# A change to a kernel

A Trainium2 kernel in raw Bass. Each change is traced through the code before it is run; then its result is given, and at the end why.

## The inputs

The reference program's inputs, by name, type and shape:

~~~text
L0_attn_x: float32 [4, 1024, 256]
L0_attn_Wc_down: float32 [256, 128]
L0_attn_Wq_up: float32 [128, 256]
L0_attn_Wkv_up: float32 [128, 32]
L0_attn_Wc_proj: float32 [256, 256]
L0_ffn_centroids: float32 [8, 256]
L0_ffn_ln_g: float32 [8, 256]
L0_ffn_ln_b: float32 [8, 256]
L0_ffn_W1: float32 [8, 256, 1024]
L0_ffn_b1: float32 [8, 1024]
L0_ffn_W2: float32 [8, 1024, 256]
L0_ffn_b2: float32 [8, 256]
~~~

## The kernel

This version passes the check below. Parts that the changes do not touch are left out, as marked.

~~~python
from contextlib import ExitStack
import concourse.bass as bass
import concourse.mybir as mybir
F32 = mybir.dt.float32
BF16 = mybir.dt.bfloat16
I32 = mybir.dt.int32
U32 = mybir.dt.uint32
ALU = mybir.AluOpType
ACT = mybir.ActivationFunctionType
AX = mybir.AxisListType.X
ds = bass.ds
P = 128
B, T, D = 4, 1024, 256
NTOK = B * T
NT = NTOK // P
TB = T // P
NH, HD = 16, 16
LAT = D // 2
GH = 4
NG = NH // GH
NQ = 512
QC = T // NQ
DC = D // P
EPS = 1e-5
SCALE = 1.0 / HD ** 0.5
LOWEST = -3.0e38
E, F = 8, 1024
FC = F // P
NPAR = 2 * DC + FC
NS = NT + E - 1
QPART = (0, 0, 0, 1, 1, 2)
KPART = (0, 1, 2, 0, 1, 0)
NR = len(QPART) * HD
KR = NR + 3
NB = B * NG
LATE = E - 2
QT = 4
RX = 4
OBT = 8
STEPS = [(c, j, max(0, j - c * (NQ // P)) * P) for c in range(QC) for j in range((c + 1) * (NQ // P))]
DIAG = [s for s, (c, j, off) in enumerate(STEPS) if j >= c * (NQ // P)]
LAST = len(STEPS) - 1
C0 = NQ // P - 1
PER = [max(1, NQ // (NQ - off) // 2 * 2) if NQ - off <= NQ // 2 else 1 for _, _, off in STEPS]
UNITS = [[tuple(range(h, h + per)) for h in range(0, GH, per)] for per in PER]
UNIT_AT = [sum(len(u) for u in UNITS[:s]) for s in range(len(STEPS) + 1)]
NU = UNIT_AT[-1]
RB = 4
RING = 4
STB = 3
SUMS = {0: (10,), 1: (11,), 3: (0,), 4: (1, 2), 5: (3,), 7: (4,), 8: (5,), 9: (6,), 10: (7,), 11: (8, 9)}
def unit_of(bank, s):
    w = NQ - STEPS[s][2]
    return bank[:, 0:PER[s] * w].rearrange("p (h q) -> p h q", h=PER[s])
BW = NQ // P
MS = GH * BW
def max_units(c):
    rows = [(h, i) for h in range(GH) for i in range(c * BW, (c + 1) * BW)]
    whole = [(h, i, k, NQ, (k + 1) * BW == i + 1) for h, i in rows for k in range((i + 1) // BW)]
    rests = [(h, i, (i + 1) // BW, (i + 1) % BW * P, True) for h, i in rows if (i + 1) % BW]
    pairs = []
    while rests:
        one = rests.pop(0)
        mate = next(k for k, two in enumerate(rests) if two[3] == NQ - one[3])
        pairs.append([one, rests.pop(mate)])
    return [[m] for m in whole] + pairs
SETS = [max_units(c) for c in range(QC)]
MAXES = SETS[0] + SETS[1]
NM = len(MAXES)
SET_FIRST = [0, len(SETS[0])]
SET_LAST = [len(SETS[0]) - 1, NM - 1]
M_STEPS = 4
FIRST = ("k", "q00", "q01", "q10", "q11")
PIECES = {"q00": (0, 2), "q01": (0, 6), "k": (1, 3), "q10": (2, 2), "q11": (2, 6)}
ORDER = list(PIECES)
VALUES_AT = (1, 8)
KEPT = 2 * QC * HD
KEYS_AT = (1, 9)
def piece_no(b, name):
    return (b - 1) * len(ORDER) + ORDER.index(name)
def rows_of(name):
    return 2 * QC * HD if name == "k" else P
LEAD = 38
EARLY = 20
MIDDLE = 45
MLAT = 5
FIRST_MLAT = (4, 5)
def schedule():
# ... lines 89 to 94 left out
    def reached(x):
        if x < c0:
            return EARLY + x * (MIDDLE - EARLY) / c0
        return MIDDLE + (x - c0) * (c1 + LEAD - MIDDLE) / (c1 - c0) if x < c1 else x + LEAD
# ... lines 99 to 105 left out
    for b in range(1, B):
# ... lines 107 to 109 left out
        marks.append((reached(cols[NU * (NG * (b - 1) + g) + UNIT_AT[s]]) + 0.2, ("values", b, None)))
    marks.sort(key=lambda m: m[0])
    events = [e for _, e in marks]
    at = [sum(v < reached(x) for v, _ in marks) for x in cols]
    return events, at
EVENTS, EVENT_AT = schedule()
TURN_AT = 3
CAST_BY_SCALAR = [EVENTS.index(("piece", 1, name)) for name in ("q00", "q01")]
LATE_AT = 4
PARTS_AT = 7
DONE = []
# ... lines 121 to 125 left out
DONE_AT = [DONE.index(event) + 1 for event in range(len(EVENTS))]
def beyond(t, start):
    return not isinstance(t, int) or t > start
def inside(t, end):
    return not isinstance(t, int) or t < end
def past(eng, sem, n):
    if beyond(n, 0):
        eng.wait_ge(sem, n)
def alone(eng, spare):
    eng.sem_inc(spare, 1)
def build(nc, x, Wc_down, Wq_up, Wkv_up, Wc_proj, centroids, ln_g, ln_b, W1, b1, W2, b2, out):
    nc.disable_value_cache = True
    with ExitStack() as ctx:
        sb = lambda name, shape, dt=F32: ctx.enter_context(nc.sbuf_tensor(name, shape, dt))
        sem = lambda name: ctx.enter_context(nc.semaphore(name))
        x1_rows = nc.dram_tensor("x1_rows", (NTOK, D), F32, kind="Internal").ap()
# ... lines 142 to 145 left out
        IDX = sb("IDX", [P, NS], I32)
        EX = sb("EX", [P, NS], I32)
# ... lines 148 to 152 left out
        Y = sb("Y", [P, NT * D])
        LT = sb("LT", [P, NTOK])
        LX = sb("LX", [P, NT, E])
# ... lines 156 to 159 left out
        PT = sb("PT", [P, NPAR, E])
# ... lines 161 to 163 left out
        G = thirds[0:E, 0:NPAR * P]
# ... lines 165 to 174 left out
def load_w2(sp, W2s, w2_v, w2_in, e):
    sp.dma_start(W2s[:, e, :].rearrange("p (c d) -> p c d", c=FC), w2_v[e]).then_inc(w2_in, 16)
def gather_first(pool, Y, x1_rows, IDX, first_x, t):
    pool.indirect_dma_start(out=Y[:, t * D:(t + 1) * D], out_offset=None, in_=x1_rows[:, :],
                            in_offset=bass.IndirectOffsetOnAxis(ap=IDX[:, t:t + 1], axis=0),
                            bounds_check=NTOK - 1, oob_is_err=False).then_inc(first_x[t], 16)
def rows_in(LT, k):
    return LT[:, k * QT * D:(k + 1) * QT * D].rearrange("p (i d) -> p i d", d=D)
def attention(nc, eps, eps2, spare, xv, Wc_down, Wq_up, Wkv_up, Wc_proj, centroids, ident, identb, Y, W1s, w1_v, w1_in,
              W2s, w2_v, w2_in, LT, LX, Wpx, xr_in, x1_rows, causal, thirds, lg, G, params, masks, IDX, EX, PT):
    below, ones, ints, intp = masks
    with ExitStack() as ctx:
        sb = lambda name, shape, dt=F32: ctx.enter_context(nc.sbuf_tensor(name, shape, dt))
        sem = lambda name: ctx.enter_context(nc.semaphore(name))
        psum = lambda name, shape, dt=F32: ctx.enter_context(nc.psum_tensor(name, shape, dt))
# ... lines 190 to 192 left out
        Q = W2s[:, 0:4, :].rearrange("p e f -> p (e f)").bitcast(BF16)\
            .rearrange("p (g c h q) -> p g c h q", g=NG, c=QC, h=GH)
        room_kv = sb("room_kv", [P, 4 * NQ])
        K = [room_kv[:, k * T // 2:(k + 1) * T // 2].bitcast(BF16) for k in range(2)]
        V = [room_kv[:, T + k * 2 * TB * HD:T + (k + 1) * 2 * TB * HD].rearrange("p (j d u) -> p j d u", j=TB, u=2)
# ... lines 198 to 202 left out
        MP = [sb(f"MP{k}", [P, QC + 1, MS]) for k in range(2)]
        mx = sb("mx", [P, MS])
        mr = sb("mr", [P, 2, MS])
        NMX = [sb(f"NMX{c}", [P, 3, MS], BF16) for c in range(QC)]
        MT = [sb(f"MT{c}", [3 * MS, P], BF16) for c in range(QC)]
# ... lines 208 to 216 left out
        def parts(name):
            if name == "k":
                return [t[:, :] for t in (K1, K2, K3)]
            c = int(name[-1])
            return [t[:, int(name[1]), c * NQ:(c + 1) * NQ] for t in (T1, T2, T3)]
        def weights(name):
            half = 2 * int(name[1])
            return WqT[:, half:half + 2, :, :].rearrange("p g d h -> p (g d h)")
        def piece(pe, b, name, bank):
            if name == "k":
                for c in range(QC):
                    last = pe.matmul(bank[2 * c * HD:2 * (c + 1) * HD, :], Wkv[:, :],
                                     LT[:, b * T + c * NQ:b * T + (c + 1) * NQ], start=True, stop=True)
                return last
            c = int(name[-1])
            return pe.matmul(bank, weights(name), LT[:, b * T + c * NQ:b * T + (c + 1) * NQ], start=True, stop=True)
        def send_keys(sp, b, part):
            for r in range(len(KPART)):
                for c in range(QC):
                    if KPART[r] == part:
                        sp.dma_start(K[b % 2][r * HD:(r + 1) * HD, c * NQ:(c + 1) * NQ],
                                     (K1, K2, K3)[part][2 * c * HD:(2 * c + 1) * HD, :]).then_inc(k_in, 16)
        def send_queries(sp, g, part):
            half, quarter = divmod(g, 2)
            rows = slice(quarter * GH * HD, (quarter + 1) * GH * HD)
            for r in range(len(QPART)):
                for c in range(QC):
                    if QPART[r] == part:
                        sp.dma_start(Q[r * HD:(r + 1) * HD, g, c, :, :].rearrange("d h q -> d (h q)"),
                                     (T1, T2, T3)[part][rows, half, c * NQ:(c + 1) * NQ]).then_inc(q_in[g], 16)
        bank = psum("bank", [P, 8, NQ])
        W = QT * D
        X = Y
        XN = [W1s[:, 0, (2 + k) * F:(3 + k) * F].rearrange("p (i d) -> p i d", i=QT) for k in range(2)]
        XT = [W1s[:, c, e * F:(e + 1) * F].rearrange("p (c t) -> p c t", c=DC) for c, e in ((1, 2), (1, 3), (0, 5), (0, 1), (1, 1))]
        Wd = W1s[:, 0, 4 * F:4 * F + DC * LAT].rearrange("p (c n) -> p c n", c=DC)
        LC = W1s[:, 0, 4 * F + D:4 * F + D + NQ]
        Cn = W1s[0:E, 0, 4 * F + D + NQ:5 * F]
        SD = sb("SD", [P, NT])
        CT = sb("CT", [P, DC, 2 * HD])
        fold = sb("fold", [P, 2, E])
        cm = sb("cm", [P, 2 * DC])
        st = [sb(f"x_st{k}", [P, QT, 6]) for k in range(3)]
        mv = [sb(f"x_mv{k}", [P, QT, 2]) for k in range(3)]
        rs = [sb(f"x_rs{k}", [P, QT]) for k in range(3)]
        root_eps = sb("root_eps", [P, 1])
        left = [R1] + [W1s[:, 1, 4 * F + k * NQ:4 * F + (k + 1) * NQ] for k in range(len(FIRST) - 1)]
        xtp = [bank[:, DC * k:DC * (k + 1), :] for k in range(2)]
        ltp = [bank[:, 4, :]] * (NT // QT - 2) + [bank[:, 0, :], bank[:, 3, :]]
# ... lines 266 to 289 left out
        first1 = sem("first1")
        first_left = sem("first_left")
        first2 = sem("first2")
        first3 = sem("first3")
        HT = QT - 1
        def x_of(t, i):
            return X[:, t * W + i * D:t * W + (i + 1) * D]
        def normalise(eng, t, i):
            return eng.tensor_scalar(XN[t % 2][:, i, :], x_of(t, i), mv[t % 3][:, i, 0:1], rs[t % 3][:, i:i + 1],
                                     ALU.subtract, ALU.mult)
        def spot(name):
            i = FIRST.index(name)
            return i, room[i % 2][0:rows_of(name), :], left[i][0:rows_of(name), :]
        def norm_sync(sp):
            for t in range(N1):
                sp.dma_start(X[:, t * W:(t + 1) * W].rearrange("p (i d) -> p i d", d=D),
                             xv[:, t * QT:(t + 1) * QT, :]).then_inc(x_in[t], 16)
                if t == 1:
                    sp.dma_start(Wd[:, :, :], Wc_down.rearrange("(c p) n -> p c n", p=P)).then_inc(w_in, 16)
                    sp.dma_start(Wq[:, :], Wq_up[:, :]).then_inc(w_in, 16)
                    sp.dma_start(Wkv[:, :], Wkv_up[:, :]).then_inc(w_in, 16)
                    sp.dma_start(Cn, centroids[:, :]).then_inc(c_in, 16)
            def made(name, part):
                sp.wait_ge((first1, first2, first3)[part], FIRST.index(name) + 1)
            sp.wait_ge(ones_set, 6)
            for part in range(3):
                made("k", part)
                send_keys(sp, 0, part)
                made("q01", part)
                send_queries(sp, 0, part)
        def norm_gpsimd(pool):
            pool.memset(ident[:, :], 0.0).then_inc(masks_made, 1)
            pool.memset(identb[:, :], 0.0).then_inc(masks_made, 1)
            pool.memset(causal[:, :], 0.0).then_inc(masks_made, 1)
            pool.wait_ge(masks_made, 3)
            for m in (ident, identb):
                pool.affine_select(out=m[:, :], in_=m[:, :], compare_op=ALU.not_equal, fill=1.0, base=0,
                                   pattern=[[-1, P]], channel_multiplier=1).then_inc(masks_made, 1)
            m = causal[:, NQ - P:NQ]
            pool.affine_select(out=m, in_=m, compare_op=ALU.is_ge, fill=LOWEST, base=0,
                               pattern=[[-1, P]], channel_multiplier=1).then_inc(masks_made, 1)
            pool.memset(CT[:, :, :], 0.0).then_inc(folds, 1)
            pool.wait_ge(masks_made, 6)
            for h in range(2):
                pool.tensor_tensor(fold[:, h, :], ident[:, 64 * h:64 * h + E], ident[:, 64 * h + 32:64 * h + 32 + E],
                                   ALU.add).then_inc(folds, 1)
            def third(name):
                i, _, rest = spot(name)
                pool.wait_ge(first2, i + 1)
                pool.tensor_tensor(parts(name)[2], rest, parts(name)[1], ALU.subtract).then_inc(first3, 1)
            def part(t):
                pool.wait_ge(rstd, t + 1)
                past(pool, xt_ready, t - 1)
                for i in range(HT, QT):
                    normalise(pool, t, i).then_inc(xn_pool, 1)
            part(0)
            part(1)
            pool.wait_ge(w_in, 48)
            pool.tensor_copy(WqT[:, :, :, :], Wq[:, :].rearrange("p (g h d) -> p g d h", g=NG, h=GH))\
                .then_inc(wq_turned, 1)
            for k in range(2):
                pool.memset(K[k][:, :], 1.0).then_inc(ones_set, 1)
            for k in range(2):
                pool.memset(V[k][:, :, :, :], 1.0).then_inc(ones_set, 1)
                pool.memset(MP[k][:, :, :], LOWEST).then_inc(ones_set, 1)
            part(2)
            part(3)
            third("k")
            third("q00")
            part(4)
            third("q01")
            for t in range(5, N1):
                part(t)
            third("q10")
            third("q11")
        def x_logits(dve, b):
            dve.wait_ge(lx_folded, b + 1)
            tiles = slice(b * TB, (b + 1) * TB)
            dve.tensor_tensor(LX[:, tiles, :].rearrange("p (h i) e -> p h i e", h=2),
                              lxp[b][:, 0:TB * E].rearrange("p (i h e) -> p h i e", i=QT, h=2),
                              SD[:, tiles].rearrange("p (h i) -> p h i", h=2).unsqueeze(3)
                              .broadcast_to([P, 2, QT, E]), ALU.mult).then_inc(lx_done, 1)
        def norm_vector(dve):
            dve.memset(eps[:, :], EPS).then_inc(eps_set, 1)
            dve.memset(eps2[:, :], EPS * EPS)
            def statistics(t, k):
                dve.wait_ge(x_in[t], 16)
                for i in range(QT):
                    last = dve.bn_stats(st[k][:, i, :], x_of(t, i))
                last.then_inc(stats, 1)
                dve.wait_ge(stats, t + 1)
                past(dve, xn_dve, HT * (t - 2))
                past(dve, xn_pool, (QT - HT) * (t - 2))
                for i in range(QT):
                    last = dve.bn_aggr(mv[k][:, i, :], st[k][:, i, :])
                last.then_inc(aggr, 1)
            def inverse(t, k):
                dve.wait_ge(sd_ready, t + 1)
                past(dve, xn_pool, (QT - HT) * (t - 2))
                dve.reciprocal(rs[k][:, :], SD[:, t * QT:(t + 1) * QT]).then_inc(rstd, 1)
            def centre():
                dve.wait_ge(c_in, 16)
                dve.tensor_reduce(cm[0:E, 0:1], Cn, AX, ALU.add).then_inc(c_step, 1)
                dve.wait_ge(c_step, 1)
                dve.tensor_scalar(cm[0:E, 1:2], cm[0:E, 0:1], -1.0 / D, None, ALU.mult).then_inc(c_step, 1)
                dve.wait_ge(c_step, 2)
                dve.tensor_scalar(Cn, Cn, cm[0:E, 1:2], None, ALU.add).then_inc(c_step, 1)
            def remainder(name):
                i, bank, rest = spot(name)
                dve.wait_ge(first1, i + 1)
                dve.tensor_tensor(rest, bank, parts(name)[0], ALU.subtract).then_inc(first_left, 1)
                if name == "k":
                    dve.tensor_copy(R1[KEPT:2 * KEPT, :], bank).then_inc(v_copied, 1)
            def norm(t):
                dve.wait_ge(rstd, t + 1)
                past(dve, xt_ready, t - 1)
                for i in range(HT):
                    normalise(dve, t, i).then_inc(xn_dve, 1)
# ... lines 408 to 420 left out
            remainder("k")
            remainder("q00")
            statistics(4, 1)
            remainder("q01")
            inverse(4, 1)
            norm(4)
# ... lines 427 to 439 left out
        def down(pe, t):
            pe.wait_ge(xt_copied, t + 1)
            past(pe, lt_copied, t)
            for c in range(DC):
                mm = pe.matmul(ltp[t], Wd[:, c, :], XT[t % 5][:, c, :], start=c == 0, stop=c == DC - 1)
            mm.then_inc(lt_ready, 1)
        def x_parts(pe, b):
            pe.wait_ge(c_copied, 1)
            if 0 < b < B - 1:
                pe.wait_ge(lx_done, b)
            for h in range(2):
                for c in range(DC):
                    at = 32 * (2 * h + c)
                    mm = pe.matmul(lxp[b][at:at + 32, :], CT[:, c, :], XT[(2 * b + h) % 5][:, c, :], start=True, stop=True)
            mm.then_inc(lx_ready, 1)
        def x_fold(pe, b):
            pe.wait_ge(folds, 3)
            pe.wait_ge(lx_copied, b + 1)
            for i in range(QT):
                mm = pe.matmul(lxp[b][:, 2 * E * i:2 * E * (i + 1)], LC[:, i * P:(i + 1) * P],
                               fold[:, :, :].rearrange("p h e -> p (h e)"), start=True, stop=True)
            mm.then_inc(lx_folded, 1)
        def norm_tensor(pe):
            pe.wait_ge(masks_made, 6)
            for _ in range(3):
                pe.matmul(room[0][:, :], ident[:, :], causal[:, :], start=True, stop=True)
            pe.wait_ge(w_in, 48)
            def turn(t):
                past(pe, xt_copied, t - 1)
                for i in range(QT):
                    if i < HT:
                        pe.wait_ge(xn_dve, HT * t + i + 1)
                    else:
                        pe.wait_ge(xn_pool, (QT - HT) * t + i - HT + 1)
                    for c in range(DC):
                        last = pe.transpose(xtp[t % 2][:, c, i * P:(i + 1) * P], XN[t % 2][:, i, c * P:(c + 1) * P],
                                            ident[:, :])
                last.then_inc(xt_ready, 1)
            def first(name):
                i, bank, _ = spot(name)
                pe.wait_ge(wq_turned, 1)
                pe.wait_ge(lt_copied, QC)
                past(pe, first_left, i - 1)
                if i == FIRST.index("k") + 2:
                    pe.wait_ge(v_copied, 1)
                piece(pe, 0, name, bank).then_inc(first_ready, 1)
            def c_turn():
                pe.wait_ge(c_step, 3)
                for c in range(DC):
                    last = pe.transpose(lxp[0][:, c * E:(c + 1) * E], Cn[:, c * P:(c + 1) * P], ident[0:E, 0:E])
                last.then_inc(c_turned, 1)
            turn(0)
            turn(1)
            down(pe, 0)
            down(pe, 1)
            turn(2)
            first("k")
            first("q00")
            c_turn()
            down(pe, 2)
            turn(3)
            first("q01")
            down(pe, 3)
            x_parts(pe, 0)
            turn(4)
            first("q10")
            x_fold(pe, 0)
            down(pe, 4)
            turn(5)
            first("q11")
            x_parts(pe, 1)
            down(pe, 5)
            turn(6)
            x_fold(pe, 1)
            turn(7)
        def norm_scalar(act):
            act.wait_ge(eps_set, 1)
            act.activation(root_eps[:, :], eps[:, :], ACT.Sqrt)
            def root(t, k):
                act.wait_ge(aggr, t + 1)
                act.activation(SD[:, t * QT:(t + 1) * QT], mv[k][:, :, 1], ACT.Sqrt, bias=eps[:, :]).then_inc(sd_ready, 1)
            def x_copy(b):
                act.wait_ge(lx_ready, b + 1)
                act.activation(LC, lxp[b], ACT.Copy).then_inc(lx_copied, 1)
            def latent(t, k):
                act.wait_ge(lt_ready, t + 1)
                act.activation(LT[:, t * (QT * P):(t + 1) * (QT * P)], ltp[t], ACT.Copy).then_inc(lt_copied, 1)
            def second(name):
                i, _, rest = spot(name)
                act.wait_ge(first_left, i + 1)
                act.activation(parts(name)[1], rest, ACT.Copy).then_inc(first2, 1)
            def turned(t):
                act.wait_ge(xt_ready, t + 1)
                act.activation(XT[t % 5][:, :, :], xtp[t % 2][:, :, :], ACT.Copy).then_inc(xt_copied, 1)
            def c_copy():
                act.wait_ge(folds, 1)
                act.wait_ge(c_turned, 1)
                act.activation(CT[:, :, 0:E], lxp[0][:, 0:DC * E].rearrange("p (c e) -> p c e", c=DC),
                               ACT.Copy).then_inc(c_copied, 1)
            def first(name):
                i, bank, _ = spot(name)
                act.wait_ge(first_ready, i + 1)
                act.activation(parts(name)[0], bank, ACT.Copy).then_inc(first1, 1)
# ... lines 543 to 551 left out
            first("k")
            first("q00")
            second("k")
            latent(2, 0)
            second("q00")
            c_copy()
            turned(3)
            root(4, 1)
            first("q01")
            second("q01")
            latent(3, 1)
            x_copy(0)
# ... lines 564 to 580 left out
        PR = [W2s[:, 4 + k, :].rearrange("p (h q) -> p h q", h=GH) for k in range(RB - 1)]
        late = [W1s[:, c, LATE * F:E * F].rearrange("p (h q) -> p h q", h=GH) for c in range(DC)]
        PR.append(late[0])
        OS, DEN = [late[1][:, c, :] for c in range(QC)], [late[1][:, QC + c, :] for c in range(QC)]
        RC = [sb(f"RC{c}", [P, 2 * GH * NQ // P]) for c in range(QC)]
        den_rows = nc.dram_tensor("den_rows", (QC, 2 * GH, NQ), F32, kind="Internal").ap()
        YT = Y[:, :].rearrange("p (c t) -> p c t", c=DC)
        ST = [bank[:, k, :] for k in range(STB)]
        OB = bank[:, STB, :]
        ring = [bank[:, k, :] for k in (6, 7, 5, 4)]
        ring_ready = sem("ring_ready")
# ... lines 592 to 612 left out
        NQD = NT // QT
        rows = [rows_in(LT, k) for k in range(RX)]
        YC = Y[:, :].rearrange("p (c t) -> p c t", c=DC)
# ... lines 616 to 629 left out
        ROOT = 5
        SOON = 4
        CHOSEN = (4 * QT, 6 * QT, NT)
        par_in = sem("par_in")
        made = sem("made")
        x1_out = [sem(f"x1_out{k}") for k in range(RX)]
        TE = NT + 1
        used = [0]
        def carve(*shape):
            size = 1
            for k in shape:
                size *= k
            at = used[0]
            used[0] += size
            assert used[0] <= 4 * NQ
            flat = room_kv[:, at:at + size]
            if len(shape) == 2:
                return flat.rearrange("p (a b) -> p a b", a=shape[0])
            return flat
# ... lines 649 to 651 left out
        part = carve(1)
        backward = carve(NT // 2).bitcast(BF16)
        keep = carve(E, TE)
        OH = carve(E * TE // 2).bitcast(BF16).rearrange("p (e t) -> p e t", e=E)
# ... lines 656 to 671 left out
        NQT = NT // OBT
        counts_q = Y[:, 0:OBT * P // 2].bitcast(BF16).rearrange("p (q t) -> p q t", t=OBT)
        counts_a = Y[:, NQ:NQ + OBT * NS // 2].bitcast(BF16).rearrange("p (a t) -> p a t", t=OBT)
        TQ = Y[:, 2 * NQ:2 * NQ + NT * P // 2].bitcast(BF16).rearrange("p (q t) -> p q t", t=NT)
        TA = Y[:, 6 * NQ:6 * NQ + NT * 3 * NS // 2].bitcast(BF16).rearrange("p (k a t) -> p k a t", k=3, t=NT)
# ... lines 677 to 687 left out
        def over(ap, shape, axis):
            return ap.unsqueeze(axis).broadcast_to(shape)
        def half_of(t):
            first = QT if t % 2 == 0 else 0
            return bank[:, first:first + QT, :]
        def pj(n):
            return half_of(n // QT)[:, n % QT, :]
# ... lines 695 to 714 left out
        MADE = 15
        def route_masks(pool):
            pool.memset(below[:, :], 1.0).then_inc(made, 1)
            pool.memset(ones[:, :], 1.0).then_inc(made, 1)
            pool.iota(ints[:, :], pattern=[[1, P]], base=0, channel_multiplier=0).then_inc(made, 1)
            pool.iota(intp[:, :], pattern=[[0, 1]], base=0, channel_multiplier=1).then_inc(made, 1)
            pool.wait_ge(made, 4)
            pool.affine_select(out=below[:, :], in_=below[:, :], compare_op=ALU.is_gt, fill=0.0, base=0,
                               pattern=[[1, P]], channel_multiplier=-1).then_inc(made, 1)
            pool.wait_ge(pj_ready, 2 * QT)
            pool.tensor_copy(counts_q, over(ints[:, :], [P, P, OBT], 2)).then_inc(made, 1)
            pool.memset(keep, 1.0).then_inc(made, 1)
            pool.memset(OH, 0.0).then_inc(made, 1)
            pool.tensor_copy(iota, ints[:, 0:2 * NT]).then_inc(made, 1)
            pool.tensor_scalar(first_slot, ints[:, 0:NT], float(P), None, ALU.mult).then_inc(made, 1)
            pool.tensor_scalar(prio, ints[:, 0:E], -1.0, float(E), ALU.mult, ALU.add).then_inc(made, 1)
            pool.tensor_scalar(part, intp[:, :], -1.0, float(P), ALU.mult, ALU.add).then_inc(made, 1)
            pool.tensor_scalar(backward, ints[:, 0:NT], -1.0, float(NT - 1), ALU.mult, ALU.add).then_inc(made, 1)
            pool.wait_ge(made, 13)
            pool.memset(keep[:, :, 0:1], 0.0).then_inc(made, 1)
            pool.tensor_scalar(counts_a, counts_q[:, 0:NS, :], float(P), None, ALU.mult).then_inc(made, 1)
        def route_tensor(pe, begin, end):
            pe.wait_ge(wp_step, 6)
# ... lines 738 to 753 left out
        def route_scalar(act):
            for t in range(NQD):
                for n in range(QT * t, QT * (t + 1) if t else 0):
                    act.wait_ge(pj_ready, n + 1)
                    past(act, squared, n - 1)
                    act.activation(square[n % 2], pj(n)[:, 0:D], ACT.Square,
                                   accum_out=ssq[:, n:n + 1]).then_inc(squared, 1)
                act.wait_ge(squared, QT * (t + 1))
                act.activation(sd2[:, t * QT:(t + 1) * QT], ssq[:, t * QT:(t + 1) * QT], ACT.Sqrt, bias=eps[:, :],
                               scale=1.0 / D).then_inc(sd2_ready, 1)
        def square_vector(dve, n):
            dve.wait_ge(pj_ready, n + 1)
            past(dve, squared, n - 1)
            dve.tensor_copy(square[n % 2], pj(n)[:, 0:D]).then_inc(pj_copied, 1)
            dve.wait_ge(pj_copied, n + 1)
            dve.tensor_tensor_reduce(square[n % 2], square[n % 2], pj(n)[:, 0:D], 1.0, 0.0, ALU.mult, ALU.add,
                                     ssq[:, n:n + 1]).then_inc(squared, 1)
        def route_vector(dve, begin, end):
            def logits(t):
                cols = slice(t * QT, (t + 1) * QT)
                dve.wait_ge(lg_step, 2 * t + 1)
                dve.tensor_tensor(lg[:, cols, :], tl[t % 2][:, :, :], LX[:, cols, :], ALU.add).then_inc(lg_step, 1)
# ... lines 776 to 807 left out
        def sort_tensor(pe):
# ... lines 809 to 812 left out
            last.then_inc(par_t, 1)
            pe.wait_ge(made, MADE)
            pe.wait_ge(oh_ready, len(CHOSEN))
            pe.matmul(tot, ones[:, :], OH, start=True, stop=True).then_inc(counts, 1)
            pe.matmul(pfx, below[:, :], OH[:, :, 1:TE], start=True, stop=True).then_inc(counts, 1)
            for t in range(NT):
                if t % OBT == 0:
# ... lines 820 to 823 left out
        def sort_scalar(act):
            act.wait_ge(par_t, 1)
            act.activation(PT[:, :, :].rearrange("p k e -> p (k e)"), ptp, ACT.Copy)
        def choose(dve, k):
            first, end = (0,) + CHOSEN[:k], CHOSEN[k]
            ts, width, n = slice(first[-1], end), end - first[-1], 4 * k
            dve.wait_ge(made, MADE)
            dve.wait_ge(lg_step, 2 * end // QT)
            dve.tensor_reduce(best[:, ts], lg[:, ts, :], AX, ALU.max).then_inc(rt, 1)
# ... lines 833 to 841 left out
        def sort_vector(dve):
            n = [4 * len(CHOSEN)]
            def then(ins):
                n[0] += 1
                ins.then_inc(rt, 1)
                dve.wait_ge(rt, n[0])
# ... lines 848 to 866 left out
            for h in range(NQT):
# ... lines 868 to 872 left out
                dve.wait_ge(eq_ready, h + 1)
                dve.tensor_scalar(TA[:, 1, :, ts], TA[:, 0, :, ts], part, None, ALU.mult).then_inc(tables_ready, 1)
                dve.tensor_tensor(TA[:, 2, :, ts], TA[:, 0, :, ts], over(backward[:, ts], [P, NS, OBT], 1),
                                  ALU.mult).then_inc(tables_ready, 1)
# ... lines 877 to 882 left out
            dve.scalar_tensor_tensor(out=IDX[:, :], in0=slp[:, NS:2 * NS], scalar=-float(P), in1=tok,
                                     op0=ALU.mult, op1=ALU.add)
        block = ctx.enter_context(nc.Block())
        def parts_sent(eng, b, name):
            if name == "k":
                eng.wait_ge(k_in, 16 * QC * len(QPART) * b)
            else:
                for g in (2 * int(name[1]), 2 * int(name[1]) + 1):
                    eng.wait_ge(q_in[g], 16 * QC * len(QPART) * b)
        @block.tensor
        def _(pe):
            def values(b, bank):
                pe.wait_ge(v_copied, b + 1)
                rows = slice(KEPT, 2 * KEPT)
                for i in range(BW):
                    last = pe.transpose(bank[:, i * KEPT:(i + 1) * KEPT], R1[rows, i * P:(i + 1) * P], ident[rows, rows])
                return last
            def neg_max(r, c, bank):
                pe.wait_ge(nmx_ready, QC * r + c + 1)
                return pe.transpose(bank[0:3 * MS, 0:P // 2].bitcast(BF16), NMX[c][:, :, :], identb[:, :])
            def maxes(r, n, bank):
                b, g = divmod(r, NG)
                if n == 0:
                    pe.wait_ge(k_in, 16 * QC * len(QPART) * (b + 1))
                    pe.wait_ge(q_in[g], 16 * QC * len(QPART) * (b + 1))
                at = 0
                for h, i, k, w, _ in MAXES[n]:
                    last = pe.matmul(bank[:, at:at + w], Q[0:NR, g, i // BW, h, i % BW * P:(i % BW + 1) * P],
                                     K[b % 2][0:NR, k * NQ:k * NQ + w], start=True, stop=True)
                    at += w
                return last
            def event(k):
# ... lines 915 to 922 left out
                elif kind == "values":
                    last = values(a, bank)
                else:
                    last = piece(pe, a, b, bank[0:rows_of(b), :])
                last.then_inc(ring_ready, 1)
            def scores(n, s, u):
# ... lines 929 to 936 left out
                for i, h in enumerate(UNITS[s][u - UNIT_AT[s]]):
                    last = pe.matmul(dst[:, i, :], K[b % 2][0:KR, j * P:(j + 1) * P],
                                     Q[0:KR, g, c, h, off:NQ], start=True, stop=True)
                last.then_inc(st_ready, 1)
            def pv(n, s):
                c, j, off = STEPS[s]
                pe.wait_ge(exp_done, NU * n + UNIT_AT[s + 1])
                if s in DIAG:
                    pe.wait_ge(masked, len(DIAG) * n + DIAG.index(s) + 1)
                if j == 0:
                    pe.wait_ge(o_copied, QC * n + c)
                if s == 0 and n == 0:
                    pe.wait_ge(lx_done, B)
                if s == 0 and n % NG == 0:
                    pe.wait_ge(ring_done, DONE_AT[EVENTS.index(("values", n // NG, None))])
                for h in range(GH):
                    last = pe.matmul(OB[32 * h:32 * h + 32, off:NQ],
                                     V[n // NG % 2][:, j, :, :].rearrange("p d u -> p (d u)"),
                                     PR[(len(STEPS) * n + s) % RB][:, h, off:NQ], start=j == 0, stop=s in (C0, LAST))
                last.then_inc(pv_done, 1)
            norm_tensor(pe)
            for k in range(EVENT_AT[0]):
                if k == 2:
                    pe.wait_ge(lx_done, B - 2)
                if k == 3:
                    pe.wait_ge(lt_copied, N1 - 2)
                if k == LATE_AT:
                    down(pe, N1 - 2)
                if k == PARTS_AT:
                    pe.wait_ge(xt_copied, N1)
                    x_parts(pe, B - 2)
                if k == PARTS_AT + 3:
                    x_fold(pe, B - 2)
                event(k)
            pe.wait_ge(lx_done, B - 1)
            pe.wait_ge(lt_copied, N1 - 1)
            for n in range(NB):
                for s in range(len(STEPS)):
                    for u in range(UNIT_AT[s], UNIT_AT[s + 1]):
                        scores(n, s, u)
                        for k in range(EVENT_AT[NU * n + u], EVENT_AT[NU * n + u + 1]):
# ... lines 978 to 1010 left out
            sort_tensor(pe)
        @block.scalar
        def _(act):
            def second(b, name):
                act.wait_ge(ring_done, DONE_AT[EVENTS.index(("piece", b, name))])
                parts_sent(act, b, name)
                act.activation(parts(name)[1], R1[0:rows_of(name), :], ACT.Copy).then_inc(part2, 1)
            def first_part(k):
                _, b, name = EVENTS[k]
                act.wait_ge(ring_ready, k + 1)
                parts_sent(act, b, name)
                act.activation(parts(name)[0], ring[k % RING][0:rows_of(name), :], ACT.Copy).then_inc(part1, 1)
            def out_copy(n, c):
                act.wait_ge(pv_done, len(STEPS) * n + (LAST if c else C0) + 1)
                past(act, o_out[c], 32 * n)
                act.activation(OS[c], OB[:, :], ACT.Copy).then_inc(o_copied, 1)
# ... lines 1027 to 1054 left out
            sort_scalar(act)
        @block.vector
        def _(dve):
            def first_part(k, b, name):
                parts_sent(dve, b, name)
                dve.tensor_copy(parts(name)[0], ring[k % RING][0:rows_of(name), :]).then_inc(part1, 1)
            def residual(k):
                _, b, name = EVENTS[k]
                dve.wait_ge(part1, piece_no(b, name) + 1)
                dve.wait_ge(part3, piece_no(b, name))
                rows = rows_of(name)
                if name == "k":
                    dve.tensor_copy(R1[KEPT:KEPT + rows, :], ring[k % RING][0:rows, :]).then_inc(v_copied, 1)
                dve.tensor_tensor(R1[0:rows, :], ring[k % RING][0:rows, :], parts(name)[0], ALU.subtract)\
                   .then_inc(ring_done, 1)
            def values(k, b):
                v = ring[k % RING][:, 0:BW * KEPT].rearrange("p (i c u d) -> p c i u d", i=BW, c=QC, u=2)[:, :, :, 1, :]
                to = V[b % 2][:, :, :, 0].rearrange("p (c i) d -> p c i d", c=QC)
                past(dve, pv_done, len(STEPS) * NG * (b - 1))
                dve.tensor_copy(to, v).then_inc(ring_done, 1)
            def max_rows(k, r, c):
                b, g = divmod(r, NG)
                if r:
                    dve.wait_ge(m_in[(r - 1) % NG][c], 16 * ((r - 1) // NG + 1))
                dve.tensor_copy(MT[c][:, :], ring[k % RING][0:3 * MS, 0:P // 2].bitcast(BF16)).then_inc(ring_done, 1)
            def take_max(k, r, n):
                done = DONE_AT[k]
                chunks = MAXES[n]
                if n in SET_FIRST and r >= 2:
                    dve.wait_ge(nmx_ready, QC * (r - 2) + SET_FIRST.index(n) + 1)
                if any(chunk[-1] for chunk in chunks):
                    past(dve, ring_done, done - 2)
                at = 0
# ... lines 1088 to 1098 left out
            def merge(k, r):
                dve.wait_ge(ring_done, DONE_AT[k])
                past(dve, nmx_ready, QC * r)
                dve.tensor_tensor(mx[:, :], MP[r % 2][:, 1, :], MP[r % 2][:, 2, :], ALU.max).then_inc(merged, 1)
            def inverse(n, c):
                dve.wait_ge(o_out[c], 32 * (n + 1))
                dve.reciprocal(RC[c][:, :], RC[c][:, :]).then_inc(inverted, 1)
            def out_copy(n, c):
                dve.wait_ge(pv_done, len(STEPS) * n + (LAST if c else C0) + 1)
                dve.wait_ge(o_out[c], 32 * n)
                dve.tensor_copy(OS[c], OB[:, :]).then_inc(o_copied, 1)
            def centre_rows():
                dve.wait_ge(wp_in, 16)
                dve.tensor_reduce(cm[:, 0:DC], Wpx[:, :, 0:D], AX, ALU.add).then_inc(wp_step, 1)
                dve.wait_ge(wp_step, 1)
                dve.tensor_scalar(cm[:, DC:2 * DC], cm[:, 0:DC], -1.0 / D, None, ALU.mult).then_inc(wp_step, 1)
                dve.wait_ge(wp_step, 2)
                for c in range(DC):
                    dve.tensor_scalar(Wpx[:, c, 0:D], Wpx[:, c, 0:D], cm[:, DC + c:DC + c + 1], None, ALU.add)\
                       .then_inc(wp_step, 1)
# ... lines 1119 to 1175 left out
            def third(b, name, left):
                pool.wait_ge(part2, piece_no(b, name) + 1)
                parts_sent(pool, b, name)
                _, p2, p3 = parts(name)
                pool.tensor_tensor(p3, left, p2, ALU.subtract).then_inc(part3, 1)
# ... lines 1181 to 1190 left out
                def then(op):
                    step[0] += 1
                    op.then_inc(m_step, 1)
                    pool.wait_ge(m_step, base + step[0])
# ... lines 1195 to 1201 left out
            def normalise(n, c):
                b, g = divmod(n, NG)
                pool.wait_ge(den_in[c], 16 * (n // 2 + 1))
                y = YT[:, g // 2, b * T + c * NQ:b * T + (c + 1) * NQ]
                pool.tensor_tensor(y, y, DEN[c], ALU.mult).then_inc(normed, 1)
            def splits(lo, hi):
                for k in range(lo, hi):
                    kind, r, n = EVENTS[k]
                    if kind == "max" and n in SET_LAST:
                        split_max(r, SET_LAST.index(n))
# ... lines 1212 to 1236 left out
        def _(sp):
            def keys(b):
                for part, made in enumerate((part1, part2, part3)):
                    sp.wait_ge(made, piece_no(b, "k") + 1)
                    send_keys(sp, b, part)
            def queries(b, g):
                for part, made in enumerate((part1, part2, part3)):
                    if b:
                        sp.wait_ge(made, piece_no(b, f"q{g // 2}1") + 1)
                    send_queries(sp, g, part)
            def send_max(r, c):
                b, g = divmod(r, NG)
                sp.wait_ge(ring_done, DONE_AT[EVENTS.index(("m", r, c))])
                sp.dma_start(Q[NR:NR + 3, g, c, :, :].rearrange("a h q -> a (h q)"), MT[c][:, :]).then_inc(m_in[g][c], 16)
            def send_out(n, c):
                b, g = divmod(n, NG)
                sp.wait_ge(o_copied, QC * n + c + 1)
                rows = slice(g % 2 * GH * HD, (g % 2 + 1) * GH * HD)
                y = YT[rows, g // 2, b * T + c * NQ:b * T + (c + 1) * NQ]
                sp.dma_start(y, OS[c][0:P:2, :]).then_inc(o_out[c], 16)
                past(sp, den_out[c], 16 * (n // 2))
                sp.dma_start(RC[c][rows, :], OS[c][1:P:2 * HD, :]).then_inc(o_out[c], 16)
            def store_den(n, c):
                sp.wait_ge(inverted, n // 2 * QC + c + 1)
                past(sp, den_in[c], 16 * (n // 2))
                sp.dma_start(den_rows[c], RC[c][:, :]).then_inc(den_out[c], 16)
            def spread_den(n, c):
                sp.wait_ge(den_out[c], 16 * (n // 2 + 1))
                past(sp, normed, (n // 2 - 1) * QC + c + 1)
                sp.dma_start(DEN[c], den_rows[c].unsqueeze(1).broadcast_to([2 * GH, HD, NQ])).then_inc(den_in[c], 16)
            def sends(lo, hi):
                for k in range(lo, hi):
                    kind, r, c = EVENTS[k]
                    if kind == "m":
                        send_max(r, c)
# ... lines 1272 to 1274 left out
            for n in range(NB):
                b, g = divmod(n, NG)
                for s in range(len(STEPS)):
                    if n == 0 and s in (5, 9):
                        queries(0, 2 if s == 5 else 3)
                    if s == 4 and n == 1:
                        sp.wait_ge(lt_copied, N1)
                        sp.wait_ge(first3, len(FIRST))
                        sp.wait_ge(lx_done, B)
                    if s == 4 and n == NB - 3:
# ... lines 1285 to 1323 left out
            at = 0
            for part in params:
                sp.dma_start(G[:, at:at + part.shape[1]], part[:, :]).then_inc(par_in, 16)
                at += part.shape[1]
            route_sync(sp, store_den, spread_den)
def experts(nc, spare, b2, ident, eps, eps2, Y, W1s, w1_in, W2s, w2_in, x1_rows, LT, IDX, EX, PT, first_x, out):
    with ExitStack() as ctx:
        sb = lambda name, shape, dt=F32: ctx.enter_context(nc.sbuf_tensor(name, shape, dt))
        sem = lambda name: ctx.enter_context(nc.semaphore(name))
        psum = lambda name, shape, dt=F32: ctx.enter_context(nc.psum_tensor(name, shape, dt))
        RING = 8
        FH = F // NQ
        b2s = sb("b2s", [P, E * D])
        XG = sb("XG", [P, D])
        X1, XF = Y[:, 0:RING * D], Y[:, RING * D:2 * RING * D]
        XN = sb("XNf", [P, D])
        XNT = sb("XNT", [P, 2 * DC * P])
        WS = LT[:, 0:DC * F].rearrange("p (c f) -> p c f", c=DC)
        HT = [LT[:, DC * F + k * F:DC * F + (k + 1) * F].rearrange("p (f t) -> p f t", f=FC) for k in range(2)]
        z1 = sb("z1", [P, D])
        on = sb("on", [P, D])
        O = sb("O", [P, D])
# ... lines 1346 to 1360 left out
        aggr = sem("aggr3")
        rooted = sem("rooted")
        inverted = sem("inverted")
        xf_ready = sem("xf3_ready")
        xn_ready = sem("xn3_ready")
        on_ready = sem("on_ready")
        xt_ready = sem("xt2_ready")
        xnt_ready = sem("xnt_ready")
        h_ready = sem("h_ready")
        ws_ready = sem("ws_ready")
        relued = sem("relued")
        y_ready = sem("y_ready")
        biased = sem("biased")
        z1_ready = sem("z1_ready")
        o_ready = sem("o_ready")
        io_set = sem("io_set")
        scattered = sem("scattered")
        AHEAD = 3
        block = ctx.enter_context(nc.Block(no_gpsimd_drain=True))
        def expert(eng, t):
            return eng.value_load(EX[0:1, ds(t, 1)], min_val=0, max_val=E - 1)
        def norms_of(t):
            have = [k for k, u in enumerate((t - 1, t + AHEAD)) if 0 <= u < NS]
            return have[0], have[-1] + 1
        def steps(eng, step, first, end):
            for t in range(first):
                step(t, t % 2)
            with eng.Fori(0, (end - first) // 2) as t2:
                for i in range(first, first + 2):
                    step(2 * t2 + i, i % 2)
            for t in range(first + (end - first) // 2 * 2, NS):
                step(t, t % 2)
        def ring(buf, t):
            return buf[:, ds((t % RING) * D, D)]
        @block.sync
        def _(sp):
            sp.wait_ge(first_x[1], 16)
            sp.dma_start(b2s[:, :], b2.rearrange("(u e) d -> u (e d)", u=1).broadcast_to([P, E * D])).then_inc(b2_in, 16)
        @block.gpsimd
        def _(pool):
            def gather(t):
                pool.wait_ge(x1_kept, t)
                alone(pool, spare)
                pool.tensor_copy(ig[:, :], IDX[:, ds(t, 1)]).then_inc(ig_set, 1)
                pool.wait_ge(ig_set, t - RING + 1)
                alone(pool, spare)
                pool.indirect_dma_start(out=XG[:, :], out_offset=None, in_=x1_rows[:, :],
                                        in_offset=bass.IndirectOffsetOnAxis(ap=ig[:, :], axis=0),
                                        bounds_check=NTOK - 1, oob_is_err=False).then_inc(gathered, 16)
            def keep(t):
                pool.wait_ge(gathered, 16 * (t - RING + 1))
                alone(pool, spare)
                pool.tensor_copy(ring(X1, t), XG[:, :]).then_inc(x1_kept, 1)
            def scatter(t):
                past(pool, scattered, 16 * t)
                alone(pool, spare)
                pool.tensor_copy(io[:, :], IDX[:, ds(t, 1)]).then_inc(io_set, 1)
                pool.wait_ge(io_set, t + 1)
                pool.wait_ge(o_ready, t + 1)
                alone(pool, spare)
                pool.indirect_dma_start(out=out.rearrange("b t d -> (b t) d"),
                                        out_offset=bass.IndirectOffsetOnAxis(ap=io[:, :], axis=0),
                                        in_=O[:, :], in_offset=None,
                                        bounds_check=NTOK - 1, oob_is_err=False).then_inc(scattered, 16)
# ... lines 1425 to 1440 left out
            pool.wait_ge(scattered, 16 * NS)
        @block.tensor
        def _(pe):
            def turn_x(t):
                pe.wait_ge(xn_ready, t + 1)
                past(pe, xnt_ready, DC * t)
                for c in range(DC):
                    last = pe.transpose(xp[:, c * P:(c + 1) * P], XN[:, c * P:(c + 1) * P], ident[:, :])
                last.then_inc(xt_ready, 1)
            def up(t, k, halves=range(FH)):
                pe.wait_ge(xnt_ready, DC * (t + 1))
                for i in halves:
                    pe.wait_ge(ws_ready, FH * t + i + 1)
                    for f in range(FC // FH):
                        at = (i * (FC // FH) + f) * P
                        for c in range(DC):
                            mm = pe.matmul(hp[k][i][:, f, :], WS[:, c, at:at + P], XNT[:, (k * DC + c) * P:(k * DC + c + 1) * P],
                                           start=c == 0, stop=c == DC - 1)
                    mm.then_inc(h_ready, 1)
            def down(t, k, e):
                past(pe, z1_ready, t)
                pe.wait_ge(relued, FC * (t + 1))
                for f in range(FC):
                    mm = pe.matmul(yp[:, :], HT[k][:, f, :], W2s[:, ds(e, 1), f * D:(f + 1) * D],
                                   start=f == 0, stop=f == FC - 1)
                mm.then_inc(y_ready, 1)
            def step(t, k):
                e = expert(pe, t)
                if inside(t + 1, NS):
                    up(t + 1, 1 - k)
                if inside(t + 2, NS):
                    turn_x(t + 2)
                down(t, k, e)
# ... lines 1474 to 1478 left out
            steps(pe, step, 1, NS - 2)
        @block.scalar
        def _(act):
            def roots(t, lo, hi):
                act.wait_ge(aggr, t + AHEAD + 1)
                last = act.activation(sd[:, lo:hi], mv[:, lo:hi, 1], ACT.Sqrt, bias=eps[:, :])
                if hi == 2:
                    last = act.activation(sd[:, 2:3], mv[:, 1, 1:2], ACT.Sqrt, bias=eps2[:, :], scale=1.0 + EPS)
                last.then_inc(rooted, 1)
            def copy_w(t):
                e = expert(act, t)
                for i in range(FH):
                    past(act, h_ready, FH * (t - 1) + i + 1 if beyond(t, 0) else 0)
                    act.activation(WS[:, :, i * NQ:(i + 1) * NQ], W1s[:, :, ds(e * F + i * NQ, NQ)], ACT.Copy)\
                       .then_inc(ws_ready, 1)
            def relu(t, k):
                e = expert(act, t)
                past(act, y_ready, t - 1)
                for i in range(FH):
                    act.wait_ge(h_ready, FH * t + i + 1)
                    for f in range(FC // FH):
                        ff = i * (FC // FH) + f
                        act.activation(HT[k][:, ff, :], hp[k][i][:, f, :], ACT.Relu,
                                       bias=PT[:, 2 * DC + ff, ds(e, 1)]).then_inc(relued, 1)
            def step(t, k):
                roots(t, *(norms_of(t) if isinstance(t, int) else (0, 2)))
                if inside(t + 2, NS):
                    copy_w(t + 2)
                if inside(t + 1, NS):
                    relu(t + 1, 1 - k)
# ... lines 1509 to 1517 left out
        def _(dve):
            def affine(t, e):
                dve.wait_ge(xt_ready, t + 1)
                past(dve, h_ready, FH * (t - 1))
                for c in range(DC):
                    dve.tensor_scalar(XNT[:, ds((t % 2) * (DC * P) + c * P, P)], xp[:, c * P:(c + 1) * P], PT[:, c, ds(e, 1)],
                                      PT[:, DC + c, ds(e, 1)], ALU.mult, ALU.add).then_inc(xnt_ready, 1)
            def step(t, lo, hi, turn=True):
                k = t + AHEAD
                a, c = t + AHEAD, t - 1
# ... lines 1528 to 1561 left out
                def apply(slot, root, dst, src):
                    return dve.tensor_scalar(dst, src, mv[:, slot, 0:1], rs[:, root:root + 1], ALU.subtract, ALU.mult)
# ... lines 1564 to 1586 left out
_INS = ['L0_attn_x', 'L0_attn_Wc_down', 'L0_attn_Wq_up', 'L0_attn_Wkv_up', 'L0_attn_Wc_proj', 'L0_ffn_centroids',
        'L0_ffn_ln_g', 'L0_ffn_ln_b', 'L0_ffn_W1', 'L0_ffn_b1', 'L0_ffn_W2', 'L0_ffn_b2']
_OUTS = [((4, 1024, 256), 'float32')]
def kernel(**inputs):
# ... lines 1591 to 1596 left out
    for name in _INS:
        a = _np.ascontiguousarray(inputs[name])
        arrays[f"in_{name}_dram"] = a
        args.append(nc.dram_tensor(f"in_{name}_dram", a.shape, _mybir.dt.from_np(a.dtype), kind="ExternalInput").ap())
    for i, (shape, dtype) in enumerate(_OUTS):
        dt = _mybir.dt.from_np(_np.dtype(dtype))
        args.append(nc.dram_tensor(f"out_{i}_dram", shape, dt, kind="ExternalOutput").ap())
# ... lines 1604 to 1608 left out
~~~

## The check

Each version is built for the chip and then run in the instruction-level simulator with its race detector on. The run must end, and the outputs must be finite and agree with the reference within bounds. A version can fail by a data race, a semaphore race, a deadlock, NaN or inf, wrong values, a read of memory that it has not written, or a refusal by the build. The simulator fills memory that was never written with NaN and refuses most reads of bytes that still belong to an earlier tile. The race detector takes semaphore waits and drains, with what follows from them, as order. Queue order serves between TensorE's matmuls and transposes, except in the row-tile case below; on another engine it does not order a compute instruction's write after an earlier compute instruction's read, whatever the distance. It also counts as data races, when nothing orders them, two engines on one PSUM bank and 32-partition quadrant, reads included; two matmuls from different row tiles of one tiling mode into one bank and quadrant; and two Pool instructions in which different Q7 cores both read or both write the same 16 partitions, the cores being counted from each operand's start partition. A wait on an engine's compute instruction covers its earlier compute instructions. Most reads of SBUF or PSUM bytes last written under another tensor's name are refused, padding included.

## Change 1, to the kernel above

~~~diff
--- before.py
+++ after.py
@@ -236,11 +236,11 @@
                     if KPART[r] == part:
                         sp.dma_start(K[b % 2][r * HD:(r + 1) * HD, c * NQ:(c + 1) * NQ],
                                      (K1, K2, K3)[part][2 * c * HD:(2 * c + 1) * HD, :]).then_inc(k_in, 16)
-        def send_queries(sp, g, part):
+        def send_queries(sp, g, part, chunks=range(QC)):
             half, quarter = divmod(g, 2)
             rows = slice(quarter * GH * HD, (quarter + 1) * GH * HD)
             for r in range(len(QPART)):
-                for c in range(QC):
+                for c in chunks:
                     if QPART[r] == part:
                         sp.dma_start(Q[r * HD:(r + 1) * HD, g, c, :, :].rearrange("d h q -> d (h q)"),
                                      (T1, T2, T3)[part][rows, half, c * NQ:(c + 1) * NQ]).then_inc(q_in[g], 16)
@@ -312,11 +312,12 @@
             def made(name, part):
                 sp.wait_ge((first1, first2, first3)[part], FIRST.index(name) + 1)
             sp.wait_ge(ones_set, 6)
-            for part in range(3):
-                made("k", part)
-                send_keys(sp, 0, part)
-                made("q01", part)
-                send_queries(sp, 0, part)
+            for name, part in (("k", 0), ("q00", 0), ("k", 1), ("q00", 1), ("k", 2), ("q00", 2), ("q01", 0), ("q01", 1), ("q01", 2)):
+                made(name, part)
+                if name == "k":
+                    send_keys(sp, 0, part)
+                else:
+                    send_queries(sp, 0, part, (int(name[2]),))
         def norm_gpsimd(pool):
             pool.memset(ident[:, :], 0.0).then_inc(masks_made, 1)
             pool.memset(identb[:, :], 0.0).then_inc(masks_made, 1)
@@ -511,7 +512,7 @@
             down(pe, 5)
             turn(6)
             x_fold(pe, 1)
-            turn(7)
+            return lambda: turn(7)
         def norm_scalar(act):
             act.wait_ge(eps_set, 1)
             act.activation(root_eps[:, :], eps[:, :], ACT.Sqrt)
@@ -954,8 +955,12 @@
                                      V[n // NG % 2][:, j, :, :].rearrange("p d u -> p (d u)"),
                                      PR[(len(STEPS) * n + s) % RB][:, h, off:NQ], start=j == 0, stop=s in (C0, LAST))
                 last.then_inc(pv_done, 1)
-            norm_tensor(pe)
+            last_turn = norm_tensor(pe)
             for k in range(EVENT_AT[0]):
+                if k == 0:
+                    pe.wait_ge(first_left, len(FIRST))
+                if k == 1:
+                    last_turn()
                 if k == 2:
                     pe.wait_ge(lx_done, B - 2)
                 if k == 3:
@@ -1376,7 +1381,7 @@
         io_set = sem("io_set")
         scattered = sem("scattered")
         AHEAD = 3
-        block = ctx.enter_context(nc.Block(no_gpsimd_drain=True))
+        block = ctx.enter_context(nc.Block())
         def expert(eng, t):
             return eng.value_load(EX[0:1, ds(t, 1)], min_val=0, max_val=E - 1)
         def norms_of(t):
~~~

### Trace

1. The hunks in order.
 - `send_queries` gains `chunks=range(QC)`; it touches `Q`, `T1..T3`, `q_in[g]`.
 - `norm_sync` now sends in the order k, q00 per part, then q01 per part; it touches `first1`, `first2`, `first3`, `k_in`, `q_in[0]`.
 - `norm_tensor` returns a lambda for `turn(7)` in place of running it; it touches `xtp[1]`, `XN[1]`, `xt_ready`.
 - The tensor block waits for `first_left` 5 before event 0 and runs `last_turn()` before event 1.
 - The experts' `Block` loses `no_gpsimd_drain=True`.

2. The default of `chunks`. `queries(b, g)` still calls `send_queries(sp, g, part)`, so it walks c = 0, 1 as before. The new calls pass `(int(name[2]),)`: "q00"[2] is 0 and "q01"[2] is 1, so the tuples are (0,) and (1,).

3. Counts for `q_in[0]`. QPART holds three zeros, two ones and one two. The q00 sends give 3 + 2 + 1 = 6 DMAs with c = 0, and q01 gives 6 with c = 1. The total is 12 × 16 = 192, and `maxes` waits for `16 * QC * len(QPART) * (b + 1)` = 192 at b = 0. `send_keys` still runs once for each part, so `k_in` also reaches 192. These waits are on full totals, so the new order of DMA completion cannot satisfy them early.

4. Is each source written before its DMA reads it? q00 part 0 reads `T1[0:64, 0, 0:512]`, after `first1 >= 2`. ACT runs `first("k")`, then `first("q00")`, so the count 2 means q00. q00 part 1 waits for `first2 >= 2`; ACT runs `second("k")`, then `second("q00")`. Part 2 waits for `first3 >= 2`; Pool runs `third("k")`, `third("q00")`. q01 waits for 3 on each, and the printed orders put q01 third on each. Each of the three semaphores rises from one engine in order. The destinations are disjoint: 16-row groups of `Q` by r and 512-column chunks by c. The q00 sends read columns 0:512 of the sources and q01 is written to columns 512:1024, so sending q00 before q01 exists is safe.

5. Can sync now block something it feeds? All of `norm_sync`'s x and weight loads are issued before these waits. The longest wait is `first3 >= 3`, from `third("q01")`, which follows Pool's `part(4)`. That needs `rstd` 5 and `xt_ready` 3, produced by turns 0 to 2. Nothing here needs `turn(7)`.

6. What did the old position of `turn(7)` protect? It waited on `xn_dve` up to 3·7 + 3 = 24, the products of DVE's `norm(7)`, and so covered DVE instructions before them. Event 0 writes `ring[0]`, bank 6, and event 1 bank 7. `room`'s definition is left out, but the later guards name bank 5 (k = 2, `lx_done`) and bank 4 (k = 3, `lt_copied`), leaving 6 and 7 for `room`. Its last users are q10 at i = 3, in `room[1]`, and q11 at i = 4, in `room[0]`.

7. Does `pe.wait_ge(first_left, len(FIRST))` replace that protection? `remainder(name)` first waits for `first1 >= i + 1`, so ACT's copy out of the bank is done; then it reads the bank and increments `first_left`. The value 5 therefore covers the DVE and ACT reads of all five pieces. The extra copy of "k" into `R1[KEPT:2 * KEPT]` comes earlier in DVE's order than q00's remainder. A wait on an engine's compute instruction covers its earlier compute instructions, so that read is included too. Bank 6 and bank 7 are free when event 0 starts.

8. Is 5 reachable, or does it hang? PE issues `first("q11")` after `turn(5)`, before the wait. `first_left` must reach 5 for `act.wait_ge(first_left, i + 1)` in `second("q11")`, which feeds `third("q11")` and the later `sp.wait_ge(first3, len(FIRST))`. The DVE and ACT lines for q11 are left out, so whether ACT places it behind `turned(7)` is not printed. Such a placement would wait for `xt_ready` 8, which now follows this wait. However, old event 0 had to be ordered after q11's remainder on bank 6; the printed old protection was `norm(7)`, feeding `turn(7)`. That places the remainder, and the ACT copy feeding it, ahead of `turn(7)`. A hidden wait in `event` is the only residue.

9. Does event 0 itself wait on `turn(7)`? If it is the first max, it waits for `k_in` 192 and `q_in[0]` 192. By step 5 those depend on Pool through `third("q01")` and ACT through `second("q01")`, printed before `latent(3, 1)`. ACT may later stand at `turned(7)` waiting for `xt_ready` 8, but the work for event 0 is already past. Event 0's consumer is not needed before the ring returns to bank 6 at event 4. No cycle is visible.

10. `turn(7)` at k = 1. `past(pe, xt_copied, t - 1)` waits for 6, so ACT has copied `xtp[1]` from turn 5; banks 2 and 3 are then clear of readers. Events 0 to 3 use banks 6, 7, 5, 4, so none lies in 2 or 3. XN comes through the `xn_dve` and `xn_pool` waits: 22, 23, 24 and 8. Of PE's turns, `norm(7)` and `part(7)` need only `xt_ready` 6, from turns 0 to 5. PE's `turn(6)` is still before this. No producer needs event 1.

11. Later consumers. `down(pe, N1 - 2)` at k = 4 waits for `xt_copied` 7 and writes bank 0. `x_parts(pe, B - 2)` at k = 7 waits for `xt_copied` N1 = 8, which follows `turned(7)`, after k = 1. Hence the lambda must run, and `EVENT_AT[0]` exceeds 10 because k = 10 carries `x_fold`. `xt_ready` still rises in turn order, with `turn(6)` before `turn(7)`.

12. Could anyone overwrite `XN[1]` or banks 2, 3 on the strength of `ring_ready >= 1`, which used to imply `turn(7)`? Event 0's consumer writes max buffers, outside the W1s columns of `XN`. The printed sync wait at n = 1 asks for `lt_copied` N1, which implies `turned(7)`. Scores into banks 0 to 2 are on PE behind `pe.wait_ge(lx_done, B - 1)` and `pe.wait_ge(lt_copied, N1 - 1)`. `xtp[1]` is also read by `turned(7)`; x_parts's `xt_copied` 8 wait precedes those scores.

13. Names: `first_left` and `FIRST` are in scope of the tensor closure, and the lambda closes over `turn`. No operand changes its engine or memory.

14. The experts' block. Dropping the option restores the form `nc.Block()` that the attention block uses. Pool's last line is `pool.wait_ge(scattered, 16 * NS)`, so a drain at the end has only finished work behind it, and extra draining removes no order.

15. Weighing. The riskiest new access is event 0's matmul into bank 6 ahead of `turn(7)`; `pe.wait_ge(first_left, len(FIRST))` closes it, with `dve.wait_ge(first1, i + 1)` covering ACT. The remaining risk is a hang through left-out lines of `norm_scalar` and `norm_vector`, which the old order argues against. The forecast is that the version passes.

Verdict before the run: it passes the check (chance of passing: 86 in 100).

### Result

The version passed the check. It also gave the right result on a Trainium2 chip.

## Why change 1 passed

A near version failed with a data race:

~~~text
PsumBankConflict: PSUM bank conflict (core 0): PE WRITE(bank) and the earlier DVE READ(bank) both use PSUM bank 6, partitions 0-31, and nothing orders them: the earlier instruction is DVE instruction #104 and engine PE is only synchronized with DVE instructions through #103.
Prior Instruction I-6388 : DVE TensorTensor wait:S[first1]>=5 out=[dt.float32@W1s_set+13824:[[16384, 128], [1, 512]]] in=[dt.float32@bank_set+3072:[[4096, 128], [1, 512]], dt.bfloat16@W2s_set+30208:[[32768, 128], [1, 512]]] op=AluOpType.subtract  update:S[first_left]++1
[cut]
~~~

From that version to this one:

~~~diff
--- before.py
+++ after.py
@@ -958,4 +958,6 @@
             last_turn = norm_tensor(pe)
             for k in range(EVENT_AT[0]):
+                if k == 0:
+                    pe.wait_ge(first_left, len(FIRST))
                 if k == 1:
                     last_turn()
@@ -1380,5 +1382,5 @@
         scattered = sem("scattered")
         AHEAD = 3
-        block = ctx.enter_context(nc.Block(no_gpsimd_drain=True))
+        block = ctx.enter_context(nc.Block())
         def expert(eng, t):
             return eng.value_load(EX[0:1, ds(t, 1)], min_val=0, max_val=E - 1)
~~~

The riskiest edit moves `turn(7)` from before event 0 to before event 1. Event 0 is written into `ring[0]`, bank 6, which had last held the q11 product. `spot` puts q11 at index 4, so it uses `room[0]`, and `remainder("q11")` reads that bank on DVE.

In the old order `turn(7)` stood between them. Its waits on `xn_dve`, up to 24, reach DVE's `norm(7)`. That order protects bank 6 if the remainder precedes `norm(7)`; those DVE lines are left out, so this is inferred.

The near version moved the turn without a replacement. Its message names the pair: a PE write, and DVE #104, a subtract waiting on `S[first1]>=5` that reads bank 6 and increments `first_left`. Its output offset 13824 equals `left[4]`: 8192 + 4096 + 1536. PE was ordered with DVE only through #103.

This version adds `pe.wait_ge(first_left, len(FIRST))` at k == 0. Five increments mean all five remainders are done. Each remainder first waits for `first1`, so ACT's copies out of the banks are done too. The rule about two engines on one bank and 32-partition quadrant is in the check and the message; the Trainium skill's PSUM page says the chip raises an error for such an overlap and does not stall.

The trace in hindsight. Step 7 decided it: it showed that `first_left` 5 covers the DVE and ACT readers of `room`. Step 6 inferred that banks 6 and 7 are `room`; the message confirms bank 6 for q11. Step 4 has one wrong width: a chunk of `Q` by c spans 4 heads of 512, so 2048 columns of the destination, and 512 is the width on the source side; the chunks are disjoint all the same. Step 8 rested on the left-out DVE and ACT lines for q11, and step 9 argued only for the case that event 0 is a max, which no printed line shows; step 12 leaned on the same view of its consumer. The pass settles that the new wait causes no hang in the simulator, and the chip run gave the right result.

To carry over. When a TensorE instruction group is moved later past a write to a reused PSUM bank, list the other-engine readers that its waits covered, and check that a wait reaching the last of those readers now stands before the write.
